# A change to a kernel

A Trainium2 kernel in raw Bass. Each change is traced through the code before it is run; then its result is given, and at the end why.

## The inputs

From the reference program:

~~~python
kernel_name = 'mk_conv_attn_hybrid_d2_conv_nhwc256_r2_b9772a'
~~~

The reference program's inputs, by name, type and shape:

~~~text
x: float32 [8, 32, 32, 128]
L0_conv_dw1: float32 [128]
L0_conv_pw1: float32 [128, 128]
L0_conv_b1: float32 [128]
L0_conv_dw2: float32 [128]
L0_conv_pw2: float32 [128, 128]
L0_conv_b2: float32 [128]
L0_conv_gamma: float32 [1]
L1_attn_W_in: float32 [584, 128]
L1_attn_conv_w: float32 [320, 4]
L1_attn_conv_b: float32 [320]
L1_attn_dt_bias: float32 [8]
L1_attn_A_log: float32 [8]
L1_attn_Dp: float32 [8]
L1_attn_gnorm_w: float32 [256]
L1_attn_norm_w: float32 [128]
L1_attn_W_out: float32 [128, 256]
L1_ffn_router_w: float32 [8, 128]
L1_ffn_w1: float32 [8, 341, 128]
L1_ffn_w2: float32 [8, 128, 341]
L1_ffn_w3: float32 [8, 341, 128]
~~~

## The kernel

This version passes the check below. Parts that the changes do not touch are left out, as marked.

~~~python
import concourse.bass as bass
from concourse import mybir
from contextlib import ExitStack
def conv_attn_ssm_moe(nc, x, xT, dw1, pw1, b1, dw2, pw2, b2, gamma, w_zdt, w_xbc, conv_w, conv_b,
                      dt_bias, a_log, d_skip, gnorm_w, norm_w, w_outT, routerT, w1T, w3T, w2T, out):
    fp32, bf16, f32r = mybir.dt.float32, mybir.dt.bfloat16, mybir.dt.float32r
    ALU, ACT, AX = mybir.AluOpType, mybir.ActivationFunctionType, mybir.AxisListType
    P = 128
    TILES = x.shape[0] // P
    NT = 8
    SEQ = NT * P
    C = x.shape[1]
    H, HD, NS = 8, 32, 32
    DI = H * HD
# ... lines 15 to 17 left out
    E, TOP = 8, 2
# ... lines 19 to 33 left out
    LN_EPS, RMS_EPS, FLT_EPS = 1e-5, 1e-5, 1.1920928955078125e-07
    ctx = ExitStack()
    with ctx:
        def sb(name, shape, dt=fp32):
            return ctx.enter_context(nc.sbuf_tensor(name, shape, dt))
# ... lines 39 to 42 left out
        ident = sb("ident", [P, P])
        identb = sb("identb", [P, P], bf16)
        tri = sb("tri", [P, P])
        ones = sb("ones", [P, P])
        trib, onesb = sb("trib", [P, P], bf16), sb("onesb", [P, P], bf16)
# ... lines 48 to 53 stand in the diff
        b2b = sb("b2b", [P, C])
        wz, wx = sb("wz", [P, DI + H + E]), sb("wx", [P, 3 * P])
        cw, cb = sb("cw", [P, 3, TAPS]), sb("cb", [P, 3])
        hrow = sb("hrow", [P, 3, H])
        gw = sb("gw", [P, 2])
        wo = sb("wo", [P, 2, C + E])
        diagD = sb("diagD", [P, 2, P])
        XT, X = sb("XT", [P, SEQ]), sb("X", [P, NT, C])
        QH, QL = sb("QH", [P, 2, SEQ], f32r), sb("QL", [P, 2, SEQ], f32r)
        V = sb("V", [P, NT, C])
        PR, PT = sb("PR", [P, SEQ]), sb("PT", [P, SEQ])
        NM, RS, RG = sb("NM", [P, NT]), sb("RS", [P, NT]), sb("RG", [P, NT])
        TA = sb("TA", [P, NT, C])
        BN = sb("BN", [P, NT, 6])
# ... lines 68 to 74 stand in the diff
        SX = sb("SX", [P, 2, 3, 2 * P])
        CTP = sb("CTP", [P, 2, 2 * P])
        TZ = sb("TZ", [P, 2, DI])
        SZ = sb("SZ", [P, 3, 2, DI])
# ... lines 79 to 105 stand in the diff
        PM = sb("PM", [P, TOP, NT, E])
        OH = sb("OH", [P, TOP, NT, E])
# ... lines 108 to 140 left out
        yg = nc.dram_tensor("results_by_choice", [PAD + 2 * E * P, C], fp32, kind="Internal").ap()
        pX, pY = ps("pX", [P, 2 * 512]), ps("pY", [P, 2 * 512])
        pa, pb, pc, pd = (ps(n, [P, 512]) for n in ("pa", "pb", "pc", "pd"))
        S = {}
# ... lines 145 to 151 stand in the diff
            if name not in S:
                S[name] = sem(name)
            return S[name]
        def upto(eng, name, base, c):
            if not isinstance(base, int):
                eng.wait_ge(s(name), base + c)
            elif base + c > 0:
                eng.wait_ge(s(name), min(base + c, TILES))
# ... lines 160 to 162 left out
        def apart(eng):
            eng.sem_inc(s("apart"), 1)
# ... lines 165 to 181 left out
        def there(base, c):
            return not isinstance(base, int) or 0 <= base + c < TILES
# ... lines 184 to 208 left out
        def _(sp):
# ... lines 210 to 214 left out
            for h in range(2):
                half = slice(h * NT // 2, (h + 1) * NT // 2)
# ... lines 217 to 314 left out
        def _(pe):
            mm = nc.tensor.matmul
            def project_q(halves):
                for h in halves:
                    mm(pX[:, 512 * h:512 * h + 512], pw1s[:], XT[:, 512 * h:512 * h + 512], start=True, stop=True).then_inc(s("q_ps"), NT // 2)
# ... lines 320 to 323 left out
            def step(base, i):
                o, k, e, d = i - 1, i - LAG, i - LAG - 1, i - 5
                fa, fb = i - 3, i - 4
                front_a, front_b = i % 2 == 1 and there(base, fa), i % 2 == 0 and there(base, fb)
                decays = i % 2 == 1 and there(base, d)
                par, half = (k // 2) % 2, k % 2
                tk = slice(P * half, P * half + P)
# ... lines 331 to 338 left out
                if there(base, i):
# ... lines 340 to 346 left out
                    for h in range(2):
                        q = slice(512 * h, 512 * h + 512)
                        ti = slice(P * i, P * i + P)
                        mm(pX[:, q], QH[:, bq, ti], QH[:, bq, q], start=True, stop=False)
                        mm(pX[:, q], QH[:, bq, ti], QL[:, bq, q], start=False, stop=False)
                        last = mm(pX[:, q], QL[:, bq, ti], QH[:, bq, q], start=False, stop=True)
                    last.then_inc(s("s_ready"), 1)
# ... lines 354 to 363 stand in the diff
                    if front_b:
                        upto(pe, "xbc01_evac", base, fb + 2)
# ... lines 366 to 375 stand in the diff
                    upto(pe, "t_ready", base, o)
                    for m in range(3):
                        last = nc.tensor.transpose(pa[:, P * m:P * m + P], SX[:, par, m, tk], ident[:])
                    mm(pa[:, 3 * P:4 * P], SX[:, par, 2, tk], CTP[:, par, tk], start=True, stop=True, skip_group_check=True).then_inc(s("xs_ready"), 1)
                if there(base, k):
# ... lines 381 to 386 left out
                    for h2 in range(2):
                        four = pY[:, 512 * h2:512 * h2 + 512].rearrange("p (h t) -> p h t", h=4)
                        for th in range(2):
                            mm(four[:, :, HP * th:HP * th + HP], NCT3[:, par, th, :], pickm[:, half * H + 4 * h2:half * H + 4 * h2 + 4, :], start=th == 0, stop=False, skip_group_check=True)
# ... lines 391 to 404 stand in the diff
                    pe.wait_ge(s("woT_ready"), 1)
                    for m in range(2):
                        mm(pd[:, 256 + E * m:256 + E * m + E], SQ[:, P * m:P * m + P], rT[:], start=True, stop=True, skip_group_check=True)
                    mm(pd[:, 256 + 2 * E:256 + 3 * E], ones[:], rT[:], start=True, stop=True, skip_group_check=True).then_inc(s("woR_ps"), 1)
# ... lines 409 to 415 stand in the diff
                    last.then_inc(s("o_ps"), 1)
                if front_a:
# ... lines 418 to 421 left out
                    for j in range(2):
                        last = nc.tensor.transpose(pc[:, P * j:P * j + P], XN[:, j, :], ident[:])
                    last.then_inc(s("xnT_ps"), 2)
                if i == 2 and there(base, -2 * NT):
# ... lines 426 to 442 stand in the diff
                        pe.wait_ge(s("woR_ready"), 1)
                    upto(pe, "st_ready", base, k)
                    upto(pe, "yo_ready", base, k)
                    nc.tensor.transpose(pd[:, :].bitcast(bf16)[0:48, 0:P], C3[:].rearrange("p a b c -> p (a b c)"), identb[:]).then_inc(s("ct3_ps"), 2)
                if i == 0 and there(base, 0):
                    upto(pe, "exp_ready", base, 1)
                    project_v()
                if base == 0 and i == 4:
                    upto(pe, "u_ready", base, 2)
# ... lines 452 to 457 left out
                    upto(pe, "exp_ready", base, i + 1)
                    project_q([i // 6])
# ... lines 460 to 465 stand in the diff
                        last = mm(pc[:, 256 * m:256 * m + 256], wx[:, P * m:P * m + P], XNT[:], start=True, stop=True, skip_group_check=True)
                    last.then_inc(s("xbc01_ps"), 2)
                if there(base, k):
                    upto(pe, "xw_ready", base, k + 1)
                    upto(pe, "bnat_ready", base, k + 1)
                    upto(pe, "st_ready", base, k)
                    upto(pe, "yo_ready", base, k)
                    if front_b:
                        upto(pe, "u_ready", base, fb + 2)
# ... lines 475 to 481 stand in the diff
                    upto(pe, "dt_ready", base, fb + 2)
                    upto(pe, "y2_ready", base, e + 1)
                    both = DT[:, (fb // 2) % 2].rearrange("p a b -> p (a b)")
# ... lines 485 to 494 left out
            def x_T(t, j):
                j, t = j % GROUP, t + j // GROUP * GROUP
                pe.wait_ge(s(f"gx{j}_loaded"), t * 4 + 16)
                nc.tensor.transpose(pa[:, 0:P], GX[:, j, 0:C], ident[:]).then_inc(s("gxt_ps"), 1)
# ... lines 499 to 509 left out
            def result(n, par, expert):
# ... lines 511 to 513 left out
                else:
                    pe.wait_ge(s("st_ready"), TILES)
                    pe.wait_ge(s("yo_ready"), TILES)
                    pe.wait_ge(s("t2_ready"), TILES)
# ... lines 518 to 529 left out
            def between(g):
                if g in PIECES:
# ... lines 532 to 538 stand in the diff
            result(SLOTS, 1, experts_of(pe, SLOTS)[0])
        @block.scalar
        def _(act):
            A = nc.scalar.activation
# ... lines 543 to 545 left out
            def take_q(base, halves):
                for h in halves:
                    q = slice(512 * h, 512 * h + 512)
                    act.wait_ge(s("q_ps"), base + NT // 2 + NT // 2 * h)
                    A(QH[:, base // NT % 2, q], pX[:, q], ACT.Identity, bias=pcol[:, 2:3]).then_inc(s("qh_ready"), NT // 2)
            def step(base, i):
                o, k, e, d = i - 1, i - LAG, i - LAG - 1, i - 5
                fa, fb = i - 3, i - 4
                front_a, front_b = i % 2 == 1 and there(base, fa), i % 2 == 0 and there(base, fb)
                decays = i % 2 == 1 and there(base, d)
                dpar, kpar = (d // 2) % 2, (k // 2) % 2
                if there(base, o):
                    upto(act, "pT_ps", base, o + 1)
                    upto(act, "o_ps", base, o)
                    A(PT[:], pY[:], ACT.Copy).then_inc(s("pt_act"), 1)
                if i % 2 == 0 and there(base, k):
                    upto(act, "conv_ready", base, k + 2)
                    upto(act, "sx_ready", base, k)
                    A(TH[:], CV[:], ACT.Tanh).then_inc(s("th_ready"), 2)
                if front_b:
                    for j in range(2):
                        upto(act, "z_ps", base, fb + j + 1)
                        upto(act, "sz_ready", base, fb)
                        A(TZ[:, j, :], (pb, pd)[j][:, 0:DI], ACT.Tanh).then_inc(s("tz_ready"), 1)
# ... lines 570 to 584 left out
                if there(base, i):
# ... lines 586 to 588 left out
                    A(PR[:], pX[:], ACT.Exp, bias=NM[:, i:i + 1], accum_out=RS[:, i:i + 1]).then_inc(s("exp_ready"), 1)
                if i % 2 == 0 and there(base, k):
                    upto(act, "sx_ready", base, k + 2)
                    A(CTP[0:NS, kpar, :], SX[NS:2 * NS, kpar, 2, :], ACT.Copy).then_inc(s("bc_ready"), 2)
                if there(base, k):
# ... lines 594 to 601 stand in the diff
                    for j in range(2):
                        last = A(XN[:, j, :], TA[:, fa % NT + j, :], ACT.Identity, bias=st[:, (fa // 2) % 2, 5, 2 + j:3 + j], scale=st[:, (fa // 2) % 2, 4, 2 + j:3 + j])
# ... lines 604 to 624 stand in the diff
                if decays:
                    upto(act, "ct3_ps", base, d + 2)
                    A(CT3[0:48, dpar, :], pd[:, :].bitcast(bf16)[0:48, 0:P], ACT.Copy)
# ... lines 628 to 637 stand in the diff
                if front_b:
                    fo = (fb % NT) * P + TAPS - 1
                    upto(act, "xbc01_evac", base, fb + 2)
# ... lines 641 to 647 left out
                if front_a:
                    fo = (fa % NT) * P + TAPS - 1
                    upto(act, "xbc2_ps", base, fa + 2)
                    A(XBC[:, 2, fo:fo + 256], pY[:, 0:256], ACT.Copy).then_inc(s("xbc2_evac"), 2)
                    upto(act, "xbc01_ps", base, fa + 2)
                    A(XBC[:, 0:2, fo:fo + 256], pc[:].rearrange("p (m t) -> p m t", m=2), ACT.Copy).then_inc(s("xbc01_evac"), 2)
                if i == 7 and there(base, -NT):
                    upto(act, "lsub_ready", base, 0)
                    A(PB[:], LG[:], ACT.Exp).then_inc(s("pexp_ready"), NT)
                if i == 0 and there(base, 0):
                    upto(act, "v_ps", base, NT)
                    upto(act, "o_ps", base, 0)
                    A(V[:].rearrange("p j c -> p (j c)"), pX[:], ACT.Copy).then_inc(s("v_copied"), NT)
                if i == 2 and there(base, -2 * NT):
# ... lines 662 to 664 left out
                    A(XA[:, 1, :, 0:C], XA[:, 0, :, 0:C], ACT.Copy).then_inc(s("xa_copied"), NT)
# ... lines 666 to 671 left out
            A(hrow[:, 1, :], hrow[:, 1, :], ACT.Exp).then_inc(s("a_exp"), 1)
# ... lines 673 to 705 left out
            def store(b, h):
                tiles = slice(b * NT + h * NT // 2, b * NT + (h + 1) * NT // 2)
                act.dma_start(out.rearrange("(t p) c -> p t c", p=P)[:, tiles, :], T2[:, tiles, :]).then_inc(s("stored"), 16)
            def between(g):
# ... lines 710 to 713 left out
                if g - 1 in ADDS:
                    act.wait_ge(s("added"), 2 * ADDS[g - 1] + 2)
# ... lines 716 to 720 left out
            for b in range(GROUPS - TURN - 6, TILES // NT):
                for h in range(2):
                    act.wait_ge(s("added"), 2 * b + h + 1)
                    store(b, h)
            act.wait_ge(s("stored"), 16 * 2 * (TILES // NT))
        @block.gpsimd
        def _(pool):
            g = nc.gpsimd
            g.memset(ident[:], 0.0).then_inc(s("filled"), 1)
# ... lines 730 to 736 stand in the diff
            pool.wait_ge(s("filled"), 2)
            g.affine_select(out=tri[:], in_=tri[:], compare_op=ALU.is_ge, fill=0.0, base=0, pattern=[[1, P]], channel_multiplier=-1)
            for j in range(3):
                g.affine_select(out=pick[:], in_=pick[:], compare_op=ALU.not_equal, fill=1.0, base=-16 * j,
                                pattern=[[-1, 16], [0, P]], channel_multiplier=1).then_inc(s("picked"), 1)
                pool.wait_ge(s("picked"), j + 1)
# ... lines 743 to 748 stand in the diff
            pool.wait_ge(s("masking"), 1)
            for th in range(2):
# ... lines 751 to 771 left out
            g.tensor_copy(ZT[:, :, C + 1], TB[:, 0, 0:2 * E]).then_inc(s("zt_ready"), 1)
# ... lines 773 to 797 left out
            def step(base, i):
                o, k, e = i - 1, i - LAG, i - LAG - 1
                fn = i - 2
                par, half = (k // 2) % 2, k % 2
# ... lines 802 to 806 left out
                if there(base, k):
                    b3 = lambda t: t[:, par, half, :, None].broadcast_to([P, H, HD])
# ... lines 809 to 824 stand in the diff
                    upto(pool, "dec_exp", base, k + 1)
                    upto(pool, "state_ps", base, k)
                    g.tensor_tensor(v3(XW), v3(XDT[:, k % 2, :]), b3(DEC), ALU.mult).then_inc(s("xw_ready"), 1)
                scatters(1)
# ... lines 829 to 839 stand in the diff
                    norm_for_experts(base, 0, NT - 1)
# ... lines 841 to 846 left out
                if i % 2 == 0 and there(base, fn):
# ... lines 848 to 859 left out
                    g.tensor_tensor(st[:, (fn // 2) % 2, 5, 0:4].rearrange("p (a b) -> p a b", a=2), st[:, (fn // 2) % 2, 4, 0:4].rearrange("p (a b) -> p a b", a=2),
                                    NMN[:, (base + fn) // NT % 2, None, fn % NT:fn % NT + 2].broadcast_to([P, 2, 2]), ALU.mult).then_inc(s("norm_ready"), 2)
# ... lines 862 to 865 left out
            def bias_x(base, h):
                pool.wait_ge(s(f"x{h}_loaded"), 2 * base + 16)
                g.tensor_tensor(X[:, 4 * h:4 * h + 4, :], X[:, 4 * h:4 * h + 4, :], b2b[:, None, :].broadcast_to([P, 4, C]), ALU.add).then_inc(s("x_biased"), 4)
# ... lines 869 to 890 left out
        def _(dve):
            v = nc.vector
            tt, ts, stt = v.tensor_tensor, v.tensor_scalar, v.scalar_tensor_tensor
            def take_ql(base, halves):
                for h in halves:
                    q = slice(512 * h, 512 * h + 512)
                    dve.wait_ge(s("qh_ready"), base + NT // 2 + NT // 2 * h)
                    stt(QL[:, base // NT % 2, q], pX[:, q], pcol[:, 2:3], QH[:, base // NT % 2, q].bitcast(fp32), ALU.add, ALU.subtract).then_inc(s("q_ready"), NT // 2)
            bc = lambda a: a[:, :, None].broadcast_to([P, NT, E])
            routing = {}
# ... lines 901 to 907 stand in the diff
                routing[b].did(tt(LG[:], LG[:], SA[:], ALU.add))
# ... lines 909 to 911 left out
            def below(b):
                routing[b].settle()
                tt(LG[:], LG[:], bc(r8[:, 0, :]), ALU.subtract).then_inc(s("lsub_ready"), NT)
# ... lines 915 to 943 left out
            def both_hot(b):
                routing[b].settle()
                tt(OHS[:], OH[:, 0], OH[:, 1], ALU.add).then_inc(s("onehot_ready"), NT)
# ... lines 947 to 964 left out
            def places(b):
                upto(dve, "places_ps", b, NT)
                bank = pb if b < TILES - NT else pc
                routing[b].did(tt(SA[:], bank[:, 2 * P + 2 * E:2 * P + 2 * E + NT * E].rearrange("p (a b) -> p a b", b=E), OFF[:, None, :].broadcast_to([P, NT, E]), ALU.add))
            def next_places(b):
                routing[b].settle()
                bank = pb if b < TILES - NT else pc
# ... lines 972 to 977 left out
            def rows(b):
# ... lines 979 to 1031 left out
            def step(base, i):
                o, k, e, d = i - 1, i - LAG, i - LAG - 1, i - 5
                fa, fb = i - 3, i - 4
                front_b = i % 2 == 0 and there(base, fb)
                decays, routes = i % 2 == 1 and there(base, d), there(base, -2 * NT)
                par, half = (k // 2) % 2, k % 2
                b = base - 2 * NT
                fpar, fslot = (fb // 2) % 2, (base + fb) // 2 % 3
                b3 = lambda t: t[:, par, half, :, None].broadcast_to([P, H, HD])
                v3 = lambda t: t[:, 0:DI].rearrange("p (h d) -> p h d", h=H)
# ... lines 1042 to 1045 left out
                if decays:
                    upto(dve, "cum_ps", base, d + 2)
                    upto(dve, "dec_exp", base, d)
                    tt(CT[:].rearrange("p m a h -> p (m a) h"), pc[:, 0:4 * H].rearrange("p (n h) -> p n h", h=H),
                       hrow[:, 1:2, :].broadcast_to([P, 4, H]), ALU.mult).then_inc(s("cum1"), 2)
                if there(base, i):
                    upto(dve, "s_ready", base, i + 1)
                    upto(dve, "exp_ready", base, i - NT + 1)
                    v.tensor_reduce(NM[:, i:i + 1], pX[:], AX.X, ALU.max, negate=True).then_inc(s("nm_ready"), 1)
# ... lines 1055 to 1059 left out
                if i % 2 == 0 and there(base, k):
                    upto(dve, "th_ready", base, k + 2)
                    stt(SX[:, par].rearrange("p a b -> p (a b)"), TH[:].rearrange("p a b -> p (a b)"), 1.0, CV[:].rearrange("p a b -> p (a b)"), ALU.add, ALU.mult).then_inc(s("sx_ready"), 2)
                if front_b:
                    for j in range(2):
# ... lines 1065 to 1081 stand in the diff
                    stt(dts[:, 1], dts[:, 0], -1.0, dts[:, 0], ALU.mult, ALU.min).then_inc(s("nau_ready"), 2)
# ... lines 1083 to 1089 stand in the diff
                if i == 3 and routes:
                    rows(b)
                if front_b:
                    upto(dve, "enau_ready", base, fb + 2)
                    ts(dts[:, 4], dts[:, 2], 2.0, None, ALU.add).then_inc(s("e2_ready"), 2)
                if base == 0 and i == 5:
                    dve.wait_ge(s("woR_ps"), 1)
                    v.tensor_copy(wo[:, :, C:], pd[:, 256:256 + 2 * E].rearrange("p (m e) -> p m e", m=2))
                    v.tensor_copy(RB[:], pd[:, 256 + 2 * E:256 + 3 * E]).then_inc(s("woR_ready"), 1)
# ... lines 1099 to 1145 left out
                if front_b:
# ... lines 1147 to 1149 left out
                    stt(DT[:, fpar], dts[:, 7], 2.0, dts[:, 3], ALU.mult, ALU.add).then_inc(s("dt_ready"), 2)
                if decays:
# ... lines 1152 to 1154 left out
                    tt(R1b[:], TOT, CUM, ALU.subtract).then_inc(s("dec_in"), 2)
                if decays:
                    upto(dve, "cum2", base, d + 2)
                    tt(R1[:], CUM, C3[:, 0], ALU.subtract).then_inc(s("cum3"), 2)
# ... lines 1159 to 1165 left out
                if decays:
                    upto(dve, "cum4", base, d + 2)
                    tt(C3[:, 2], R1[:], C3[:, 1], ALU.subtract).then_inc(s("c3_ready"), 2)
                if i == 1 and routes:
# ... lines 1170 to 1178 stand in the diff
                    upto(dve, "conv_tap2", base, d + 2)
                    for m in range(3):
# ... lines 1181 to 1184 left out
                if there(base, o):
                    upto(dve, "rg_ready", base, o + 1)
                    upto(dve, "o_ps", base, o + 1)
                    if o % 4 == 0:
                        upto(dve, "x_biased", base, o + 4)
                    stt(TA[:, o % NT, :], pa[:, 0:C], RG[:, o % NT:o % NT + 1], X[:, o % NT, :], ALU.mult, ALU.add).then_inc(s("t_ready"), 1)
                if i == 2 and routes:
                    upto(dve, "out_ps", base, e + 1)
                    places(b)
                if there(base, e):
# ... lines 1195 to 1206 stand in the diff
                    upto(dve, "t_ready", base, o + 1)
                    v.bn_stats(BN[:, o % NT, :], TA[:, o % NT, :]).then_inc(s("bn_ready"), 1)
                if there(base, e):
                    upto(dve, "t2_ready", base, e + 1)
                    apart(dve)
                    v.bn_stats(BN2[:, e % NT, :], t2).then_inc(s("bn2_ready"), 1)
# ... lines 1213 to 1223 left out
                if base == 0 and i == 4:
                    dve.wait_ge(s("woT_ps"), 1)
                    v.tensor_copy(SQ[:], pd[:, 0:256]).then_inc(s("woT_ready"), 1)
                if i in (4, 6) and there(base, NT):
# ... lines 1228 to 1235 stand in the diff
                    upto(dve, "bn2_ready", base, e + 1)
                    apart(dve)
                    v.bn_aggr(MV2[:, e % NT, :], BN2[:, e % NT, :]).then_inc(s("mv2_ready"), 1)
                if there(base, k):
                    if k % NT != 0:
                        upto(dve, "ste_ready", base, k + 1)
                        tt(ST[0:NS, :], STE[0:NS, :], pd[0:NS, DI:2 * DI], ALU.add).then_inc(s("st_ready"), 1)
                    else:
                        upto(dve, "state_ps", base, k + 1)
                        v.tensor_copy(ST[0:NS, :], pd[0:NS, DI:2 * DI]).then_inc(s("st_ready"), 1)
                        v.nop().then_inc(s("yo_ready"), 1)
# ... lines 1247 to 1262 left out
            ts(pw2s[:], pw2s[:], pcol[:, 1:2], pcol[:, 4:5], ALU.mult, ALU.mult).then_inc(s("q_setup"), 1)
# ... lines 1264 to 1267 left out
            ts(b2b[:], b2b[:], pcol[:, 4:5], None, ALU.mult).then_inc(s("b2_scaled"), 1)
# ... lines 1269 to 1283 left out
            def gated(n, par):
                dve.wait_ge(s("silu_ready"), n)
                dve.wait_ge(s("h3_ps"), n)
                tt(HT[:, par].rearrange("p k t -> p (k t)"), SH[:, par, :], pY[:, 512 * par:512 * par + HP3], ALU.mult).then_inc(s("hh_ready"), 1)
            def weights(par, expert):
                v.tensor_copy(WS[:, par, 1, :], W3[:, bass.ds(expert * HID, HID)]).then_inc(s("w3_ready"), 1)
            def take_gates(t, j):
# ... lines 1291 to 1294 left out
                v.tensor_copy(GATE[:, j, :], GX[:, j, C:C + 1]).then_inc(s("dix_ready"), 1)
# ... lines 1296 to 1306 left out
            dve.wait_ge(s("experts_loaded"), 16 * 5)
            dve.wait_ge(s("table_ready"), 1)
# ... lines 1309 to 1323 stand in the diff
                if g == TURN - 1:
                    dve.wait_ge(s("table_ready"), 2)
# ... lines 1326 to 1367 left out
~~~

## The check

Each version is built for the chip and then run in the instruction-level simulator with its race detector on. The run must end, and the outputs must be finite and agree with the reference within bounds. A version can fail by a data race, a semaphore race, a deadlock, NaN or inf, wrong values, a read of memory that it has not written, or a refusal by the build. The simulator fills memory that was never written with NaN and refuses most reads of bytes that still belong to an earlier tile.

## Change 1, to the kernel above

~~~diff
--- before.py
+++ after.py
@@ -48,6 +48,7 @@
         HP = P // 2
         pickm = sb("pickm", [P, 16, HP], bf16)
         pick = sb("pick", [P, 16, P], bf16)
+        pickc = sb("pickc", [P, 16, HD], bf16)
         mhalf = sb("mhalf", [P, 2])
         pw1s, pw2s = sb("pw1s", [P, C]), sb("pw2s", [P, C])
         pcol = sb("pcol", [P, 8])
@@ -68,7 +69,7 @@
         MV = sb("MV", [P, NT, 2])
         st = sb("st", [P, 2, 7, 4])
         XN = sb("XN", [P, 2, C])
-        TR = sb("TR", [P, NT, C])
+        TRX = sb("TRX", [P, NT, C + E])
         XNT = sb("XNT", [P, 2 * P])
         XBC = sb("XBC", [P, 3, TAPS - 1 + SEQ])
         CV, TH = sb("CV", [P, 3, 2 * P]), sb("TH", [P, 3, 2 * P])
@@ -79,27 +80,28 @@
         dts = sb("dts", [P, 10, 2, H])
         DT = sb("DT", [P, 2, 2, H])
         CT = sb("CT", [P, 2, 2, H])
-        ECUM, ETOT, DEC = (sb(n, [P, 2, 2, H]) for n in ("ECUM", "ETOT", "DEC"))
+        ETOT, DEC = (sb(n, [P, 2, 2, H]) for n in ("ETOT", "DEC"))
+        ECT = sb("ECT", [P, 2, P])
         R1 = sb("R1", [P, 2, H])
         C3 = sb("C3", [P, 3, 2, H], bf16)
         R1b = sb("R1b", [P, 2, H])
         CT3, NCT3 = sb("CT3", [P, 2, P], bf16), sb("NCT3", [P, 2, 2, P], bf16)
-        XDT = sb("XDT", [P, 2, DI + HD])
-        XW, YO, Y2 = (sb(n, [P, DI]) for n in ("XW", "YO", "Y2"))
-        YG = sb("YG", [P, DI])
-        BNAT, GT = sb("BNAT", [P, P]), sb("GT", [P, P])
+        XDT = sb("XDT", [P, 2, DI])
+        XW = sb("XW", [P, DI])
+        YO, Y2, YG = (sb(n, [P, 2, P]) for n in ("YO", "Y2", "YG"))
+        BNAT = sb("BNAT", [P, P])
         ED, M = sb("ED", [P, H, P]), sb("M", [P, H, P])
         ST, STE = sb("ST", [P, DI]), sb("STE", [P, DI])
-        SQ, SS = sb("SQ", [P, DI]), sb("SS", [P, 1])
+        SQ, SQS = sb("SQ", [P, DI]), sb("SQS", [P, P])
+        epsc = sb("epsc", [P, 1])
         RY = sb("RY", [P, 2, 2])
-        YT = sb("YT", [P, 2, P])
-        T2 = sb("T2", [P, TILES, C])
+        T2X = sb("T2X", [P, TILES, C + E])
+        T2 = T2X[:, :, 0:C]
         BN2, MV2 = sb("BN2", [P, NT, 6]), sb("MV2", [P, NT, 2])
         rs2 = sb("rs2", [P, 4, NT])
         NMN = sb("NMN", [P, 2, NT])
         XA = sb("XA", [P, TOP, NT, ROW])
         rT = sb("rT", [P, E])
-        XR, LR = (sb(n, [P, NT, E]) for n in ("XR", "LR"))
         RB = sb("RB", [P, E])
         LG, PB, SA = (sb(n, [P, NT, E]) for n in ("LG", "PB", "SA"))
         OHS = sb("OHS", [P, NT, E], bf16)
@@ -145,7 +147,7 @@
         wide = lambda a, k: a[:, k * SEQ:(k + 1) * SEQ]
         rows_ = XA[:].rearrange("p a t c -> p (a t c)")
         heads = lambda a: a[:].rearrange("p h t -> p (h t)")
-        Y01 = [[PR[:], PT[:]], [heads(ED), heads(M)], [TR[:].rearrange("p t c -> p (t c)"), X[:].rearrange("p t c -> p (t c)")],
+        Y01 = [[PR[:], PT[:]], [heads(ED), heads(M)], [TRX[:].rearrange("p t c -> p (t c)")[:, 0:SEQ], X[:].rearrange("p t c -> p (t c)")],
                [rows_[:, 0:SEQ], rows_[:, SEQ:2 * SEQ]]]
         Y01 = [[a.rearrange("p (t c) -> p t c", c=C) for a in two] for two in Y01]
         def s(name):
@@ -354,10 +356,12 @@
                 if front_b:
                     upto(pe, "xnT_ready", base, fb + 2)
                     upto(pe, "t2_ready", base, e)
-                    mm(pb[:, 0:DI + H + E], XNT[:, 0:P], wz[:], start=True, stop=True).then_inc(s("z_ps"), 1)
+                    mm(pb[:, 0:2 * P], wz[:, 0:P], XNT[:], start=True, stop=True, skip_group_check=True)
+                    mm(pb[:, 2 * P:2 * P + H + E], XNT[:, 0:P], wz[:, DI:], start=True, stop=True, skip_group_check=True).then_inc(s("z_ps"), 1)
                     upto(pe, "st_ready", base, k)
                     upto(pe, "yo_ready", base, k)
-                    mm(pd[:, 0:DI + H + E], XNT[:, P:2 * P], wz[:], start=True, stop=True).then_inc(s("z_ps"), 1)
+                    mm(pd[:, 0:2 * P], wz[:, P:2 * P], XNT[:], start=True, stop=True, skip_group_check=True)
+                    mm(pd[:, 2 * P:2 * P + H + E], XNT[:, P:2 * P], wz[:, DI:], start=True, stop=True, skip_group_check=True).then_inc(s("z_ps"), 1)
                 if there(base, e):
                     upto(pe, "m_ready", base, e + 1)
                     upto(pe, "xdt_ready", base, e + 1)
@@ -366,10 +370,10 @@
                     if decays:
                         upto(pe, "cum1", base, d + 2)
                     for h in range(H):
-                        mm(pc[:, 64 * h:64 * h + 64], M[:, h, :], XDT[:, e % 2, HD * h:HD * h + 64], start=h == 0, stop=False, skip_group_check=True)
-                    y_heads = pc[:].rearrange("p (h w) -> p h w", h=H)
+                        m, rows = h // 4, slice(HD * (h % 4), HD * (h % 4) + HD)
+                        mm(pc[rows, P * m:P * m + P], XDT[:, e % 2, HD * h:HD * h + HD], M[:, h, :], start=m == 0, stop=False, skip_group_check=True)
                     for m in range(2):
-                        last = mm(y_heads[:, 4 * m:4 * m + 4, 0:HD], SX[:, (e // 2) % 2, m, P * (e % 2):P * (e % 2) + P], diagD[:, m, :], start=False, stop=True, skip_group_check=True)
+                        last = mm(pc[:, P * m:P * m + P], diagD[:, m, :], SX[:, (e // 2) % 2, m, P * (e % 2):P * (e % 2) + P], start=False, stop=True, skip_group_check=True)
                     last.then_inc(s("ydiag_ps"), 1)
                 if there(base, k):
                     upto(pe, "bc_ready", base, k + 1)
@@ -391,14 +395,10 @@
                     for h in range(H):
                         last = mm(pY[:, P * h:P * h + P], pick[:, half * H + h, :], CT3[:, par, :], start=False, stop=True, skip_group_check=True)
                     last.then_inc(s("d_ps"), 1)
-                if there(base, e):
-                    upto(pe, "yg_ready", base, e + 1)
-                    upto(pe, "t2_ready", base, e)
-                    if front_b:
-                        upto(pe, "u_ready", base, fb + 1)
+                    upto(pe, "ect_ready", base, k)
                     for m in range(2):
-                        last = nc.tensor.transpose(pb[:, P * m:P * m + P], YG[:, P * m:P * m + P], ident[:])
-                    last.then_inc(s("yT_ps"), 1)
+                        last = mm(pc[:, 2 * P + P * m:3 * P + P * m], pickc[:, half * H + 4 * m:half * H + 4 * m + 4, :].rearrange("p h d -> p (h d)"), CT3[:, par, :], start=True, stop=True, skip_group_check=True)
+                    last.then_inc(s("ect_ps"), 1)
                 if base == 0 and i == 3:
                     pe.wait_ge(s("setup"), 1)
                 if base == 0 and i == 5:
@@ -409,7 +409,6 @@
                 if there(base, o):
                     upto(pe, "pt_act", base, o + 1)
                     upto(pe, "xdt_ready", base, k + 1)
-                    upto(pe, "gT_ready", base, k + 1)
                     upto(pe, "t_ready", base, o)
                     for j in range(NT):
                         last = mm(pa[:, 0:C], PT[:, P * j:P * j + P], V[:, j, :], start=j == 0, stop=j == NT - 1)
@@ -426,17 +425,21 @@
                     bank = pb if base < TILES + NT else pc
                     upto(pe, "y2_ready", base, e)
                     upto(pe, "onehot_ready", base, -NT)
-                    upto(pe, "yT_ready", base, e + 1)
                     mm(bank[:, 2 * P + 2 * E:2 * P + 2 * E + NT * E], trib[:], OHS[:].rearrange("p a b -> p (a b)"), start=True, stop=False, skip_group_check=True)
                     for j in range(NT):
                         later = bank[:, 2 * P + E * j + 3 * E:2 * P + E * NT + 3 * E].rearrange("p (a b) -> p a b", b=E)
                         last = mm(later, onesb[:], OHS[:, j:j + 1, :].broadcast_to([P, NT - j, E]), start=False, stop=True, skip_group_check=True)
                     last.then_inc(s("places_ps"), NT)
                 if there(base, e):
-                    upto(pe, "yT_ready", base, e + 1)
+                    upto(pe, "yg_ready", base, e + 1)
+                    upto(pe, "t2_ready", base, e)
+                    if front_b:
+                        upto(pe, "u_ready", base, fb + 1)
                     for m in range(2):
-                        last = mm(pb[:, 0:C + E], YT[:, m, :], wo[:, m, :], start=m == 0, stop=m == 1)
+                        last = mm(pb[:, 0:C + E], YG[:, m, :], wo[:, m, :], start=m == 0, stop=m == 1, skip_group_check=True)
                     last.then_inc(s("out_ps"), 1)
+                    upto(pe, "sqs_ready", base, e + 1)
+                    mm(pb[:, C + 2 * E:C + 2 * E + 2], SQS[:], ones[:, 0:2], start=True, stop=True, skip_group_check=True).then_inc(s("ss_ps"), 1)
                 if decays:
                     upto(pe, "c3_ready", base, d + 2)
                     if base == 0 and i == 5:
@@ -460,6 +463,7 @@
                 if front_a:
                     upto(pe, "xnT_ready", base, fa + 2)
                     upto(pe, "expD_ready", base, k + 1)
+                    upto(pe, "ect_ready", base, k + 1)
                     upto(pe, "pt_act", base, o + 1)
                     mm(pY[:, 0:256], wx[:, 2 * P:3 * P], XNT[:], start=True, stop=True).then_inc(s("xbc2_ps"), 2)
                     for m in range(2):
@@ -475,7 +479,8 @@
                     if decays:
                         upto(pe, "ct3_ready", base, d + 2)
                     if k % NT != 0:
-                        mm(pd[:, 0:DI], CTP[:, par, tk], ST[:], start=True, stop=True)
+                        for m in range(2):
+                            mm(pd[:, P * m:P * m + P], ST[:, P * m:P * m + P], CTP[:, par, tk], start=m == 0, stop=True, skip_group_check=True)
                     last = mm(pd[:, DI:2 * DI], BNAT[:], XW[:], start=k % NT == 0, stop=True, skip_group_check=True)
                     last.then_inc(s("state_ps"), 1)
                 if front_b:
@@ -532,7 +537,7 @@
                     step(*PIECES[g])
                 if g == TURN - 1:
                     pe.wait_ge(s("table_ready"), 2)
-            for name in ("gT_ready", "t_ready", "bnat_ready", "expD_ready", "nm_ready", "xdt_ready"):
+            for name in ("m_ready", "t_ready", "bnat_ready", "expD_ready", "nm_ready", "xdt_ready"):
                 pe.wait_ge(s(name), TILES)
             x_T(0, 0)
             slot_groups(pe, group, between)
@@ -594,8 +599,6 @@
                     upto(act, "xs_ready", base, k + 1)
                     upto(act, "state_ps", base, k)
                     A(BNAT[:], pa[:, 2 * P:3 * P], ACT.Copy).then_inc(s("bnat_ready"), 1)
-                    upto(act, "m_ready", base, k)
-                    A(GT[:], pa[:, 3 * P:4 * P], ACT.Copy).then_inc(s("gT_ready"), 1)
                 if front_a and base > 0:
                     upto(act, "norm_ready", base, fa + 2)
                     upto(act, "xnT_ps", base, fa)
@@ -604,21 +607,20 @@
                     last.then_inc(s("xn_ready"), 2)
                 if decays:
                     upto(act, "cum1", base, d + 2)
-                    A(ECUM[:, dpar], CT[:, 0], ACT.Exp)
-                    A(ETOT[:, dpar], CT[:, 1], ACT.Exp).then_inc(s("ecum_ready"), 2)
+                    A(ETOT[:, dpar], CT[:, 1], ACT.Exp).then_inc(s("etot_ready"), 2)
                 if front_b:
                     upto(act, "nau_ready", base, fb + 2)
                     A(dts[:, 2], dts[:, 1], ACT.Exp).then_inc(s("enau_ready"), 2)
                 if there(base, e):
                     upto(act, "yg_ready", base, e + 1)
-                    upto(act, "sst_ready", base, e)
-                    A(SQ[:], YG[:], ACT.Square, accum_out=SS[:]).then_inc(s("ss_ready"), 1)
+                    upto(act, "sqs_ready", base, e)
+                    A(SQ[:], YG[:].rearrange("p m t -> p (m t)"), ACT.Square).then_inc(s("sq_ready"), 1)
                 if there(base, k):
                     upto(act, "d_ps", base, k + 1)
                     A(ED[:].rearrange("p h t -> p (h t)"), pY[:], ACT.Exp).then_inc(s("expD_ready"), 1)
-                if there(base, e):
-                    upto(act, "yT_ps", base, e + 1)
-                    A(YT[:].rearrange("p a b -> p (a b)"), pb[:, 0:DI], ACT.Copy).then_inc(s("yT_ready"), 1)
+                    upto(act, "ect_ps", base, k + 1)
+                    upto(act, "yo_ready", base, k)
+                    A(ECT[:].rearrange("p m t -> p (m t)"), pc[:, 2 * P:4 * P], ACT.Exp).then_inc(s("ect_ready"), 1)
                 if front_a:
                     upto(act, "xnT_ps", base, fa + 2)
                     A(XNT[:], pc[:, 0:2 * P], ACT.Copy).then_inc(s("xnT_ready"), 2)
@@ -628,10 +630,14 @@
                     A(NCT3[0:48, dpar], pd[:, :].bitcast(bf16)[0:48, None, 0:P].broadcast_to([48, 2, P]), ACT.Copy, scale=-1.0).then_inc(s("ct3_ready"), 2)
                     upto(act, "dec_in", base, d + 2)
                     A(DEC[:, dpar], R1b[:], ACT.Exp).then_inc(s("dec_exp"), 2)
+                if there(base, e):
+                    upto(act, "ss_ps", base, e + 1)
+                    upto(act, "ry_ready", base, e)
+                    A(RY[:, 0, 0:1], pb[:, C + 2 * E:C + 2 * E + 1], ACT.Identity, bias=epsc[:], scale=1.0 / DI).then_inc(s("sst_ready"), 1)
                 if front_b:
                     upto(act, "t2_ready", base, fb - 6)
                     for j in range(2):
-                        last = A(TR[:, fb % NT + j, :], TA[:, fb % NT + j, :], ACT.Identity, bias=st[:, (fb // 2) % 2, 5, j:j + 1], scale=st[:, (fb // 2) % 2, 6, j:j + 1])
+                        last = A(TRX[:, fb % NT + j, 0:C], TA[:, fb % NT + j, :], ACT.Identity, bias=st[:, (fb // 2) % 2, 5, j:j + 1], scale=st[:, (fb // 2) % 2, 6, j:j + 1])
                     last.then_inc(s("tr_ready"), 2)
                 if i in (4, 6) and there(base, NT):
                     take_q(base + NT, [i // 6])
@@ -730,7 +736,7 @@
             g.memset(cw[:], 0.0)
             g.memset(cb[:], 0.0).then_inc(s("zeroed"), 1)
             for t, v in ((wx[:, DI + 2 * NS:], 0.0), (CTP[:], 0.0), (XBC[:, :, 0:TAPS - 1], 0.0), (CT3[:], 0.0),
-                         (ST[:], 0.0), (XDT[:, :, DI:], 0.0), (ones[:], 1.0), (onesb[:], 1.0), (mhalf[:], -0.5)):
+                         (ST[:], 0.0), (epsc[:], RMS_EPS), (ones[:], 1.0), (onesb[:], 1.0), (mhalf[:], -0.5)):
                 g.memset(t, v)
             g.memset(tri[:], 1.0)
             g.memset(pick[:], 0.0).then_inc(s("filled"), 1)
@@ -743,6 +749,7 @@
             g.affine_select(out=ident[:], in_=ident[:], compare_op=ALU.not_equal, fill=1.0, base=0, pattern=[[-1, P]], channel_multiplier=1).then_inc(s("filled"), 1)
             pool.wait_ge(s("filled"), 3)
             g.tensor_copy(trib[:], tri[:])
+            g.tensor_copy(pickc[:], pick[:, :, 0:HD])
             g.tensor_copy(identb[:], ident[:]).then_inc(s("consts"), 1)
             g.memset(NCT3[:], 0.0)
             g.memset(pickm[:], 0.0).then_inc(s("masking"), 1)
@@ -809,16 +816,16 @@
                     v3 = lambda t: t[:, 0:DI].rearrange("p (h d) -> p h d", h=H)
                     if k % NT != 0:
                         upto(pool, "st_ready", base, k)
-                        upto(pool, "ecum_ready", base, k + 1)
+                        upto(pool, "etot_ready", base, k + 1)
                         g.tensor_tensor(v3(STE)[0:NS], v3(ST)[0:NS], ETOT[0:NS, par, half, :, None].broadcast_to([NS, H, HD]), ALU.mult).then_inc(s("ste_ready"), 1)
                     else:
                         pool.sem_inc(s("ste_ready"), 1)
                 if there(base, e):
                     upto(pool, "y2_ready", base, e + 1)
                     upto(pool, "sz_ready", base, e + 1)
-                    upto(pool, "ss_ready", base, e)
-                    upto(pool, "yT_ps", base, e)
-                    g.tensor_tensor(YG[:], Y2[:], SZ[:, (base + e) // 2 % 3, e % 2, :], ALU.mult).then_inc(s("yg_ready"), 1)
+                    upto(pool, "sq_ready", base, e)
+                    upto(pool, "out_ps", base, e)
+                    g.tensor_tensor(YG[:], Y2[:], SZ[:, (base + e) // 2 % 3, :, P * (e % 2):P * (e % 2) + P], ALU.mult).then_inc(s("yg_ready"), 1)
                 scatters(0)
                 if there(base, k):
                     upto(pool, "xdt_ready", base, k + 1)
@@ -829,11 +836,11 @@
                 if i == 7 and there(base, -NT):
                     norm_for_experts(base, NT - 1, NT)
                 if there(base, e):
-                    upto(pool, "ss_ready", base, e + 1)
+                    upto(pool, "sq_ready", base, e + 1)
+                    upto(pool, "ss_ps", base, e)
+                    g.tensor_tensor(SQS[:], SQ[:, 0:P], SQ[:, P:2 * P], ALU.add).then_inc(s("sqs_ready"), 1)
+                    upto(pool, "sst_ready", base, e + 1)
                     upto(pool, "t2_ready", base, e)
-                    apart(pool)
-                    g.tensor_scalar(RY[:, 0, 0:1], SS[:], 1.0 / DI, RMS_EPS, ALU.mult, ALU.add).then_inc(s("sst_ready"), 1)
-                    upto(pool, "sst_ready", base, e + 1)
                     g.tensor_tensor(RY[:, 1, 0:1], RY[:, 0, 0:1], mhalf[:, 0:1], ALU.pow).then_inc(s("ry_ready"), 1)
                 scatters(2)
                 if i == 6 and there(base, -NT):
@@ -901,7 +908,7 @@
             def logits(base):
                 routing[base - NT] = Steps(dve, "route_steps", base, -NT, NT, 4)
                 upto(dve, "rstd2_ready", base, 0)
-                tt(LG[:], LR[:], bc(rs2[:, 1, :]), ALU.mult)
+                tt(LG[:], T2X[:, base - NT:base, C:], bc(rs2[:, 1, :]), ALU.mult)
                 routing[base - NT].did(tt(SA[:], bc(rs2[:, 3, :]), RB[:, None, :].broadcast_to([P, NT, E]), ALU.mult))
             def centred(b):
                 routing[b].settle()
@@ -1065,17 +1072,17 @@
                         bank = (pb, pd)[j]
                         upto(dve, "tz_ready", base, fb + j + 1)
                         stt(SZ[:, fslot, j, :], TZ[:, j, :], 1.0, bank[:, 0:DI], ALU.add, ALU.mult).then_inc(s("sz_ready"), 1)
-                        ts(XR[:, (fb + j) % NT, :], bank[:, DI + H:DI + H + E], st[:, fpar, 6, j:j + 1], st[:, fpar, 6, 2 + j:3 + j], ALU.mult, ALU.mult)
+                        ts(TRX[:, (fb + j) % NT, C:], bank[:, DI + H:DI + H + E], st[:, fpar, 6, j:j + 1], st[:, fpar, 6, 2 + j:3 + j], ALU.mult, ALU.mult)
                         tt(dts[:, 0, j, :], bank[:, DI:DI + H], hrow[:, 0, :], ALU.add).then_inc(s("u_ready"), 1)
                 if there(base, e):
                     upto(dve, "ydiag_ps", base, e + 1)
                     upto(dve, "yg_ready", base, e)
-                    y_heads = pc[:].rearrange("p (h w) -> p h w", h=H)[:, :, 0:HD]
+                    y_heads = pc[:, 0:2 * P].rearrange("p (m t) -> p m t", m=2)
                     if e % NT != 0:
                         upto(dve, "yo_ready", base, e + 1)
-                        last = tt(v3(Y2), y_heads, v3(YO), ALU.add)
+                        last = tt(Y2[:], y_heads, YO[:], ALU.add)
                     else:
-                        last = v.tensor_copy(v3(Y2), y_heads)
+                        last = v.tensor_copy(Y2[:], y_heads)
                     last.then_inc(s("y2_ready"), 1)
                 if front_b:
                     upto(dve, "u_ready", base, fb + 2)
@@ -1083,7 +1090,7 @@
                     ts(dts[:, 3], dts[:, 0], 0.0, None, ALU.max)
                     steps = Steps(dve, "softplus_steps", base, fb, 2, 8)
                 if there(base, k):
-                    upto(dve, "gT_ready", base, k + 1)
+                    upto(dve, "xs_ready", base, k + 1)
                     upto(dve, "xw_ready", base, k - 1)
                     upto(dve, "ydiag_ps", base, k - 1)
                     tt(v3(XDT[:, k % 2, :]), v3(pa), b3(DT), ALU.mult).then_inc(s("xdt_ready"), 1)
@@ -1170,9 +1177,8 @@
                     best_index(b, range(6, NT))
                 if there(base, k):
                     upto(dve, "expD_ready", base, k + 1)
-                    upto(dve, "gT_ready", base, k + 1)
                     upto(dve, "ydiag_ps", base, k)
-                    tt(M[:], ED[:], GT[:, None, :].broadcast_to([P, H, P]), ALU.mult).then_inc(s("m_ready"), 1)
+                    tt(M[:], ED[:], pa[:, None, 3 * P:4 * P].broadcast_to([P, H, P]), ALU.mult).then_inc(s("m_ready"), 1)
                 if i == 7 and there(base, -NT):
                     logits(base)
                 if decays:
@@ -1195,12 +1201,10 @@
                     upto(dve, "out_ps", base, e + 1)
                     upto(dve, "ry_ready", base, e + 1)
                     upto(dve, "tr_ready", base, e + 1)
-                    stt(LR[:, e % NT, :], pb[:, C:C + E], RY[:, 1, 0:1], XR[:, e % NT, :], ALU.mult, ALU.add)
+                    t2 = T2X[:, base + e, 0:C]
+                    stt(T2X[:, base + e, :], pb[:, 0:C + E], RY[:, 1, 0:1], TRX[:, e % NT, :], ALU.mult, ALU.add).then_inc(s("t2_ready"), 1)
                 if i == 2 and routes:
                     next_places(b)
-                if there(base, e):
-                    t2 = T2[:, base + e, :]
-                    stt(t2, pb[:, 0:C], RY[:, 1, 0:1], TR[:, e % NT, :], ALU.mult, ALU.add).then_inc(s("t2_ready"), 1)
                 if i == 7 and there(base, -NT):
                     logits_max(base - NT)
                 if there(base, o):
@@ -1228,8 +1232,9 @@
                     take_ql(base + NT, [i // 6])
                 if there(base, k) and k % NT != 0:
                     upto(dve, "state_ps", base, k + 1)
+                    upto(dve, "ect_ready", base, k + 1)
                     upto(dve, "y2_ready", base, k)
-                    tt(v3(YO), v3(pd), b3(ECUM), ALU.mult).then_inc(s("yo_ready"), 1)
+                    tt(YO[:], pd[:, 0:2 * P].rearrange("p (m t) -> p m t", m=2), ECT[:], ALU.mult).then_inc(s("yo_ready"), 1)
                 if there(base, e):
                     if e % NT == 0:
                         upto(dve, "rstd2_ready", base, e)
@@ -1309,15 +1314,15 @@
             weights(0, experts_of(dve, 0)[1])
             def add(b, part):
                 y0, y1 = (Y01[b % len(Y01)][c_].rearrange("p t c -> p (t c)") for c_ in range(TOP))
-                t2 = T2[:, b * NT:b * NT + NT, :].rearrange("p t c -> p (t c)")
                 h = part % 2
+                t2 = T2[:, b * NT + h * NT // 2:b * NT + (h + 1) * NT // 2, :]
                 cols = slice(h * HALF, h * HALF + HALF)
                 if part < 2:
                     dve.wait_ge(s(f"y{b % len(Y01)}{h}_loaded"), 16 * TOP * (b // len(Y01) + 1))
                     tt(y0[:, cols], y0[:, cols], y1[:, cols], ALU.add).then_inc(s("y_added"), 1)
                 else:
                     dve.wait_ge(s("y_added"), 2 * b + h + 1)
-                    tt(t2[:, cols], t2[:, cols], y0[:, cols], ALU.add).then_inc(s("added"), 1)
+                    tt(t2, t2, y0[:, cols].rearrange("p (t c) -> p t c", c=C), ALU.add).then_inc(s("added"), 1)
             def between(g):
                 if g in PIECES:
                     step(*PIECES[g])
~~~

### Trace

1. Hunks in order.
- Buffers: new `pickc` [P,16,32] bf16, `ECT`, `SQS`, `epsc`; `TR`, `T2` widen by E columns to `TRX`, `T2X`; `YO/Y2/YG` become [P,2,P]; `XDT` loses its pad; `ECUM`, `GT`, `YT`, `SS`, `XR`, `LR` go.
- PE: z written transposed into `pb`/`pd`; head matmuls write `pc[rows, ...]`; new matmuls into `pc[:, 256:512]` (`ect_ps`); the `YG` transposes go; the output matmul reads `YG`; new `ss_ps` matmul into `pb`; `yo` written transposed into `pd`; the `gT_ready` wait before the PV matmuls goes.
- ACT: `GT` and `YT` copies go; new Exp from `pc` into `ECT`; new Identity from `pb` into `RY`.
- Pool: `pickc` copy, `SQS` add, new waits.
- DVE: `XDT` waits on `xs_ready` instead of `gT_ready`; `M` reads `pa` directly; `T2X` written in one instruction; `YO` uses `ECT`; `add` reshaped.

2. Banks. `pa`, `pb`, `pc`, `pd` are each [P,512] fp32, 2 KiB a partition, one bank each if `ps` (left out) aligns them. The Trainium skill, page "PSUM — Partial Sum Buffer", says two engines among TensorE, ScalarE and VectorE on one bank and quadrant collide, even on disjoint columns and even read against read. So each removed wait is tested by bank.

3. Removed `GT` copy, and what it carried. The old ACT order in block k was `A(BNAT[:], pa[:, 2 * P:3 * P], ...)` then `A(GT[:], pa[:, 3 * P:4 * P], ...).then_inc(s("gT_ready"), 1)`. Three waiters used `gT_ready >= k+1`: DVE before `XDT`, DVE before `M`, PE before the PV matmuls. All three were thereby placed after ACT's last read of `pa` for tile k. All three waits are removed or replaced.

4. Does anything order DVE's read of `M` from `pa[:, 384:512]` against the PV matmuls into `pa[:, 0:C]`? PE order in a step with o and k both present:
- transposes and `mm(pa[:, 3 * P:4 * P], ...)` increment `xs_ready` to k+1;
- decay matmuls into `pY` increment `d_ps` to k+1;
- `ect` matmuls wait `ect_ready >= k`;
- the PV block waits `pt_act >= o+1`, `xdt_ready >= k+1`, `t_ready >= o`, then eight matmuls into `pa[:, 0:128]`.

DVE: `tt(M[:], ED[:], pa[:, None, 3 * P:4 * P]...)` waits `expD_ready >= k+1` and `ydiag_ps >= k`. `expD_ready` follows `d_ps`, so the read comes after the writer of `pa[:, 384:512]`, and it can start just as the PV matmuls run. In DVE program order `XDT` comes before `M`, so `xdt_ready = k+1` says nothing about `M(k)`. `t_ready >= o` comes from the previous step's `stt(TA...)`. `pt_act` is ACT's first instruction of the step. `m_ready` is waited by PE only as `m_ready >= e+1`, with e = k-1, which covers the previous tile's `M`. In the other direction `M(k)` has no wait on `o_ps`; `upto(dve, "o_ps", base, o + 1)` stands later, before the `TA` write. Example, base 0, k = 0, i = LAG (its value is left out; o = LAG-1 is in range once LAG >= 1): PV waits `xdt_ready >= 1`, `M(0)` waits `expD_ready >= 1`, and neither waits for the other. TensorE writes bank `pa` while VectorE reads it: an unordered same-bank pair, on all 128 partitions, at every k that has an o.

5. Does anything order ACT's `BNAT` read of `pa[:, 256:384]` against DVE's `XDT` read of `pa[:, 0:256]`? Both now wait only `xs_ready >= k+1` on the `pa` side. ACT adds `state_ps >= k`; DVE adds `xw_ready >= k-1` and `ydiag_ps >= k-1`, all from earlier tiles. The `y2_ready` block before `XDT` waits on PE and Pool counts for e. Between them no ACT-to-DVE edge for tile k is printed. That is a second same-bank pair, read against read, and it comes earlier in the step than the pair in step 4.

6. PV matmuls against the `BNAT` read. `xdt_ready` formerly implied `gT_ready`. Now PE waits `bnat_ready >= k+1` only later, in the state block. The intervening `ect_ready >= k` covers ACT work of step i-1, not `BNAT(k)`. PE lines 381 to 386 are left out and precede `d_ps`; whether they hold a wait on `bnat_ready` is unknown. This pair stays open as possible only.

7. New `ect` matmuls into `pc[:, 256:512]`. DVE reads `pc[:, 0:256]` for `Y2` after `ydiag_ps >= e+1`. The `ect` matmuls follow `ydiag` on PE and wait only `ect_ready >= k`; no `y2_ready >= e+1` is printed ahead of them, though lines 381 to 386 are unseen. The later transposes `pc[:, P*j:...]` for `xnT` have their waits in lines 418 to 421, left out; ACT's `ECT` read of the same bank is guarded only at the later `xbc01` matmuls by `ect_ready >= k+1`. A further probable bank pair on `pc`, met from k = 1.

8. `pb` after the change. DVE reads `pb[:, 0:136]` after `ry_ready >= e+1`, which follows `sst_ready`, which follows ACT's read of `pb[:, 144:145]` after `ss_ps`. That chain orders the three engines for tile e. The next PE write waits `t2_ready >= e`. The `ss` matmul has `start=True`, clearing bits only, after the output group has ended; data in columns 0:136 stay.

9. Head matmuls. h = 0..7 gives rows 0:32, 32:64, 64:96, 96:128, with m = 0 then 1. `start=m == 0` clears each quadrant once; m = 1 finds clear bits on columns 128:256 and overwrites; the `diagD` matmuls add. The same page of the Trainium skill allows this idiom with disjoint columns. `XDT` slices end at column 256, inside the narrowed tile. The `ect` matmuls come after the group closes.

10. z and `yo`. `pb[:, 0:256]` now holds channels 0:128 by two token tiles, `pd` channels 128:256, so `SZ[:, slot, j, :]` is indexed by channel half, matching `SZ[:, ..., :, P*(e%2):...]`. dt and router columns sit at 256:272, as read by DVE. In `pd`, `start=m == 0` then `start=False` on fresh columns overwrite correctly, with `start=True` at k % 8 == 0.

11. First reads. `pickc` is copied before `consts`, from `pick` after the `picked` waits. `epsc` is set before `filled`. `ECT` is written before `YO` by `ect_ready >= k+1`, and rewritten after `yo_ready >= k`. `SQS` sits between `sq_ready` and `ss_ps >= e`. Pool touches no PSUM. `M` takes one PSUM input, which is legal.

12. Deadlock check on the new chain: `yg_ready` to `sq_ready` to `sqs_ready` to `ss_ps` to `sst_ready` to `ry_ready` to `t2_ready`. ACT's Square precedes its `ss_ps` wait; Pool's `XW` precedes `SQS` and waits `dec_exp >= k+1` from an earlier decay step. PE issues `ss` before the state block. No cycle among printed lines.

13. Space. `T2X` grows by TILES*32 bytes a partition; removed tiles offset most additions. No total is formed.

14. Weighing. Layouts, accumulation flags and initialisation hold. The certain fault on printed lines is bank `pa` at the first k: ACT's `BNAT` read against DVE's `XDT` read, then DVE's `M` read against the PV matmuls, both having lost the `gT_ready` edge. The `pc` pairs come later and are only probable. A build refusal over space or the strided `out` store is less likely. The forecast is a PSUM bank conflict reported as a data race.

Verdict before the run: it fails with a data race (chance of passing: 17 in 100).

### Result

The version failed with a data race.

~~~text
PsumBankConflict: PSUM bank conflict (core 0): Activation READ(pa) and the earlier DVE READ(pa) both use PSUM bank 4, partitions 0-31, and nothing orders them: the earlier instruction is DVE instruction #89 and engine Activation is only synchronized with DVE instructions through #80.
Prior Instruction I-19911 : DVE TensorTensor wait:S[xs_ready]>=1 out=[dt.float32@XDT_set:[[512, 128], [1, 256]]] in=[dt.float32@pa_set:[[512, 128], [1, 256]], dt.float32@DT_set:[[32, 128], [1, 8], [0, 32]]] op=AluOpType.mult  update:S[xdt_ready]++1
Current Instruction I-12081 : ACT Activation wait:S[xs_ready]>=1 out=[dt.float32@BNAT_set:[[128, 128], [1, 128]]] in=[dt.float32@pa_set+256:[[512, 128], [1, 128]], 0, 1, 0] func=ActivationFunctionType.Copy  update:S[bnat_ready]++1
~~~

## Trying a fix

Step 5 found this pair: DVE instruction #89, `XDT`, and the Activation `BNAT` read both wait `xs_ready` >= 1 and share bank 4, `pa`. `XDT` needs `bnat_ready`. The same slip, a lost wait, is mended for `M`, `pc` and the `pb` routing columns.

~~~diff
--- before.py
+++ after.py
@@ -397,4 +397,5 @@
                     last.then_inc(s("d_ps"), 1)
                     upto(pe, "ect_ready", base, k)
+                    upto(pe, "y2_ready", base, e + 1)
                     for m in range(2):
                         last = mm(pc[:, 2 * P + P * m:3 * P + P * m], pickc[:, half * H + 4 * m:half * H + 4 * m + 4, :].rearrange("p h d -> p (h d)"), CT3[:, par, :], start=True, stop=True, skip_group_check=True)
@@ -414,4 +415,5 @@
                         last = mm(pa[:, 0:C], PT[:, P * j:P * j + P], V[:, j, :], start=j == 0, stop=j == NT - 1)
                     last.then_inc(s("o_ps"), 1)
+                upto(pe, "ect_ready", base, k + 1)
                 if front_a:
                     upto(pe, "xn_ready", base, fa + 2)
@@ -426,4 +428,5 @@
                     upto(pe, "y2_ready", base, e)
                     upto(pe, "onehot_ready", base, -NT)
+                    upto(pe, "u_ready", base, fb + 1)
                     mm(bank[:, 2 * P + 2 * E:2 * P + 2 * E + NT * E], trib[:], OHS[:].rearrange("p a b -> p (a b)"), start=True, stop=False, skip_group_check=True)
                     for j in range(NT):
@@ -1091,5 +1094,5 @@
                     steps = Steps(dve, "softplus_steps", base, fb, 2, 8)
                 if there(base, k):
-                    upto(dve, "xs_ready", base, k + 1)
+                    upto(dve, "bnat_ready", base, k + 1)
                     upto(dve, "xw_ready", base, k - 1)
                     upto(dve, "ydiag_ps", base, k - 1)
@@ -1178,4 +1181,5 @@
                 if there(base, k):
                     upto(dve, "expD_ready", base, k + 1)
+                    upto(dve, "o_ps", base, o + 1)
                     upto(dve, "ydiag_ps", base, k)
                     tt(M[:], ED[:], pa[:, None, 3 * P:4 * P].broadcast_to([P, H, P]), ALU.mult).then_inc(s("m_ready"), 1)
@@ -1196,5 +1200,5 @@
                     stt(TA[:, o % NT, :], pa[:, 0:C], RG[:, o % NT:o % NT + 1], X[:, o % NT, :], ALU.mult, ALU.add).then_inc(s("t_ready"), 1)
                 if i == 2 and routes:
-                    upto(dve, "out_ps", base, e + 1)
+                    upto(dve, "sst_ready", base, e + 1)
                     places(b)
                 if there(base, e):
~~~

`XDT` follows `BNAT`, so the PV matmuls follow both; `M` follows `o_ps`, whose group leaves columns 384:512 alone. `y2_ready` and `ect_ready` part the `pc` users; `u_ready` and `sst_ready` part routing from the gate and `ss` accesses of `pb`. No printed wait closes a cycle and no space is added. The risks are left-out lines that touch these banks, or a second ordering or value fault that the first conflict hid. Passing is more likely than not. Chance of passing: 66 in 100.

The patched version passed the check.

The run confirms that the patched version builds and that all six edits together pass, race detector on; it was not run on a chip. The patch cures the fault and keeps the direct `pa` read. "The same slip, a lost wait" is too wide: `M`'s read of `pa`, the `ect` matmuls, the `ss` matmul and the `RY` read are new accesses. The early `ect_ready` wait gives up overlap of `ECT` with the `pb` output matmuls and makes the later `front_a` wait redundant. No edit was tested alone.

## Why change 1 failed

The deciding rule is in the Trainium skill, page "PSUM — Partial Sum Buffer": two engines on one bank and quadrant collide, read against read and on disjoint columns included. On a chip an overlap in time raises `PSUM_COLLISION` (status 1004) and readers mostly get wrong data; not run on a chip.

Before the change, `XDT` waited on `gT_ready >= k + 1`, incremented by the `GT` copy that follows the `BNAT` copy in ACT's FIFO queue.

The trace in hindsight. Step 5 decided it, naming the reported pair.

Step 3 is right that three waits were for `gT_ready >= k+1`; it leaves out PE's loop before `x_T(0, 0)`, which waited on `gT_ready` for `TILES` and which the change moves to `m_ready`. Step 4, "`m_ready` is waited by PE only as `m_ready >= e+1`", is therefore too wide. That loop stands outside `step`, so the pair in step 4 stays unordered; the patched version orders it with `o_ps`, and no run reported it.

Step 8, "That chain orders the three engines for tile e": false at `i == 2 and routes`, where `places(b)` reads `pb` after `out_ps` and `places_ps`, unordered with the `ss` matmul into `pb` and with ACT's `RY` read (no run reported either). The patched version waits on `sst_ready` there. No step names the `yT_ready >= e + 1` wait removed before the routing matmuls, nor that PE's `u_ready` wait now stands behind them; the patched version waits on `u_ready` there, though the `onehot_ready >= base - NT` wait, raised by DVE's `both_hot(b)` after its gate reads of `pb`, already places them after those reads.

Step 14, "both having lost the `gT_ready` edge", is false for `M`: before the change `M` read `GT` in SBUF, so its read of `pa` is new, and the old `gT_ready` edge would not order it against the PV matmuls.

The result settles step 13: the build accepted the kernel. Steps 6 and 7 rested in part on left-out lines, and no run reported their pairs. The patched version orders the pair of step 6 through `bnat_ready` and `xdt_ready`, and those of step 7 through `y2_ready` and `ect_ready`. Steps 2 and 4 assumed the unprinted `ps` and `LAG`.

To carry over. When a change deletes a PSUM evacuation copy, list every wait on its semaphore and check, per bank and quadrant, that the remaining and the new ScalarE, VectorE and TensorE accesses are ordered across engines. Two readers on different engines that are ordered only after the same producer are unordered with each other, and disjoint columns of the bank do not help.
